# A change to a kernel

A Trainium2 kernel in Tile for eight cores. Each change is traced through the code before it is run; then its result is given, and at the end why.

## The inputs

From the reference program:

~~~python
kernel_name = 'mk_macaron_d1_jaxref_r4_27bbfe'
~~~

The reference program's inputs, by name, type and shape, before any split over the cores:

~~~text
L0_attn_hidden_states: bfloat16 [2, 1024, 512]
L0_attn_Wq: bfloat16 [512, 1024]
L0_attn_Wk: bfloat16 [512, 1024]
L0_attn_Wv: bfloat16 [512, 2048]
L0_attn_Wg: bfloat16 [512, 2048]
L0_attn_Ws: bfloat16 [512, 1024]
L0_attn_Wo: bfloat16 [2048, 512]
L0_attn_g_norm_weight: bfloat16 [128]
L0_ffn_w_router: bfloat16 [2, 512]
L0_ffn_w_fc: bfloat16 [2, 2048, 512]
L0_ffn_w_proj: bfloat16 [2, 512, 2048]
~~~

## The kernel

This version passes the check below. Parts that the changes do not touch are left out, as marked.

~~~python
from concourse import mybir
import concourse.bass as bass
from concourse.libnrt import PhysicalAddress
from concourse.replica_groups import get_dma_mask_from_physical, logical_to_physical_core_id
F32 = mybir.dt.float32
# ... lines 6 to 11 stand in the diff
CORES = ("core_a", "core_b", "hbm")
GROUPS = [list(range(8))]
def input_shard_spec():
    return {
        "L0_attn_hidden_states": ("core_a", None, None),
        "L0_attn_Wq": (None, CORES),
        "L0_attn_Wk": (None, CORES),
        "L0_attn_Wv": (None, CORES),
        "L0_attn_Wg": (None, CORES),
        "L0_attn_Ws": (None, CORES),
    }
def kernel(tc, ins, outs):
    nc = tc.nc
    PS = bass.MemoryType.PSUM
    x_d = ins["L0_attn_hidden_states"]
    out_d = outs[0]
    with (
        tc.sbuf_pool(name="const", bufs=1) as const,
        tc.sbuf_pool(name="wts", bufs=1) as wts,
        tc.sbuf_pool(name="acts", bufs=1) as acts,
        tc.sbuf_pool(name="small", bufs=3) as small,
    ):
        x_sb = acts.tile([128, 2, 512], BF, name="x_sb")
        x_v = x_d[0, :, :].rearrange("(t q p) d -> q p t d", t=2, q=4)
        for arm in tc.SwitchCoreId([mybir.EngineType.SP]):
            nc.sync.dma_start(out=x_sb[:], in_=x_v[arm.logical % 4])
        wr = const.tile([1, 1024], BF, name="wr")
        nc.scalar.dma_start(out=wr[:], in_=ins["L0_ffn_w_router"][:, :].flatten().unsqueeze(0))
        wfc = wts.tile([128, 2, 4, 2048], BF, name="wfc")
        wpj = wts.tile([128, 2, 16, 512], BF, name="wpj")
        for e, lo, n in ((0, 0, 1024), (0, 1024, 1024), (1, 0, 2048)):
            nc.sync.dma_start_transpose(wfc[:, e, :, lo:lo + n], ins["L0_ffn_w_fc"][e, lo:lo + n, :])
        for e, dh, lo, n in ((0, 0, 0, 2048), (1, 0, 0, 2048), (0, 1, 0, 2048), (1, 1, 0, 1024), (1, 1, 1024, 1024)):
            nc.sync.dma_start_transpose(wpj[:, e, lo // 128:(lo + n) // 128, dh * 256:dh * 256 + 256], ins["L0_ffn_w_proj"][e, dh * 256:dh * 256 + 256, lo:lo + n])
        gw_b = const.tile([128, 1], BF, name="gw_b")
        nc.sync.dma_start(out=gw_b[:], in_=ins["L0_attn_g_norm_weight"][:].unsqueeze(1))
        wA = wts.tile([128, 4, 896], BF, name="wA")
        for nm, lo, w in (("Ws", 512, 128), ("Wq", 768, 128), ("Wk", 640, 128), ("Wv", 0, 256), ("Wg", 256, 256)):
            nc.sync.dma_start(out=wA[:, :, lo:lo + w], in_=ins["L0_attn_" + nm][:, :].rearrange("(k p) c -> p k c", p=128))
        wo = wts.tile([128, 16, 512], BF, name="wo")
        ident = const.tile([128, 128], BF, name="ident")
        ones = const.tile([128, 128], BF, name="ones")
        tri = const.tile([128, 128], BF, name="tri")
        sign = const.tile([1, 2, 128], BF, name="sign")
        nc.vector.memset(sign[:, 0, :], -1.0)
        nc.vector.memset(sign[:, 1, :], 1.0)
        zeros = const.tile([128, 128], BF, name="zeros")
        nc.gpsimd.memset(zeros[:], 0.0)
        mhalf = const.tile([128, 8], F32, name="mhalf")
        nc.vector.memset(ones[:], 1.0)
        nc.vector.memset(mhalf[:], -0.5)
        nc.gpsimd.affine_select(out=tri[:], in_=ones[:], pattern=[[1, 128]], compare_op=ALU.is_ge, fill=0.0, base=0, channel_multiplier=-1)
        nc.gpsimd.affine_select(out=ident[:], in_=tri[:], pattern=[[-1, 128]], compare_op=ALU.is_ge, fill=0.0, base=0, channel_multiplier=1)
        bds = [const.tile([128, 2, 2, 192], BF, name=f"bd{i}") for i in range(3)]
        for t_ in bds:
            nc.gpsimd.memset(t_[:], 0.0)
        mask4 = const.tile([128, 4, 128], BF, name="mask4")
        gw = const.tile([128, 1], F32, name="gw")
        wdiff = const.tile([128, 512], F32, name="wdiff")
        def late_constants():
            for i in range(4):
# ... lines 73 to 91 stand in the diff
        nb = acts.tile([128, 2], F32, name="nb")
        rs = acts.tile([128, 2], F32, name="rs")
        ve = acts.tile([128, 2], F32, name="ve")
        dl = acts.tile([128, 2], F32, name="dl")
        dc = acts.tile([128, 2], F32, name="dc")
        m1 = acts.tile([128, 2], BF, name="m1")
        xn = acts.tile([128, 2, 512], BF, name="xn")
        junk = acts.tile([128, 512], BF, name="junk")
        x1 = acts.tile([128, 2, 512], F32, name="x1")
        x2 = acts.tile([128, 2, 512], F32, name="x2")
        def rsqrt(out, in_, n):
            nc.gpsimd.tensor_tensor(out=out, in0=in_, in1=mhalf[:, 0:n], op=ALU.pow)
        def keep_warm(n, scratch, rhs):
            for _ in range(n):
                nc.tensor.matmul(scratch, ident[:], rhs, start=True, stop=True, skip_group_check=True)
        def stats(src, t, st=None, bias=True):
            if st is None:
                st = small.tile([128, 6], F32, name="st")[:]
                nc.vector.bn_stats(out=st, in_=src[:, t, :])
            nc.vector.bn_aggr(out=mv[:, t, :], in_=st)
            nc.vector.tensor_scalar(out=ve[:, t:t + 1], in0=mv[:, t, 1:2], scalar1=1e-5, scalar2=None, op0=ALU.add)
            rsqrt(rs[:, t:t + 1], ve[:, t:t + 1], 1)
            if not bias:
                return
            nc.gpsimd.tensor_scalar(out=nb[:, t:t + 1], in0=mv[:, t, 0:1], scalar1=rs[:, t:t + 1], scalar2=-1.0, op0=ALU.mult, op1=ALU.mult)
        def layernorm_T(src, t, psum):
            nc.vector.tensor_scalar(out=xn[:, t, :], in0=src[:, t, :], scalar1=mv[:, t, 0:1], scalar2=rs[:, t:t + 1], op0=ALU.subtract, op1=ALU.mult)
            tp = psum[:].rearrange("p j (k t) -> p (j k) t", k=2)
            for k in range(4):
                nc.tensor.transpose(tp[:, k, :], xn[:, t, k * 128:(k + 1) * 128], ident[:])
            if t == 0:
                nc.scalar.copy(xnT[t][:], tp)
            else:
                nc.vector.tensor_copy(xnT[t][:], tp)
        def route(src, t):
            stats(src, t, bias=(t == 0))
            choose(src, t)
        def choose(src, t):
            nc.vector.tensor_tensor_reduce(out=junk[:], in0=src[:, t, :], in1=wdiff[:], scale=1.0, scalar=0.0, op0=ALU.mult, op1=ALU.add, accum_out=dl[:, t:t + 1])
            nc.vector.scalar_tensor_tensor(out=dc[:, t:t + 1], in0=mv[:, t, 0:1], scalar=wsum[:], in1=dl[:, t:t + 1], op0=ALU.mult, op1=ALU.subtract)
            nc.vector.tensor_scalar(out=m1[:, t:t + 1], in0=dc[:, t:t + 1], scalar1=0.0, scalar2=None, op0=ALU.is_lt)
            if t == 0:
# ... lines 134 to 140 stand in the diff
                tc.sbuf_pool(name="ffn_one", bufs=1) as f1,
            ):
                yT = [pacc.tile([128, 2, 256], F32, name=f"yT{h}") for h in range(2)]
                P = f1.tile([128, 2, 256], BF, name="P")
                PT = f1.tile([128, 2, 256], BF, name="PT")
                pos = f1.tile([128, 2, 3], F32, name="pos")
                cf = f1.tile([128, 2], F32, name="cf")
# ... lines 148 to 158 stand in the diff
                    for t in range(2):
                        nc.vector.tensor_scalar(out=sel[:, t, 0:n], in0=iota[:, bass.ds(lo, n)], scalar1=pos[:, t, bass.ds(e, 1)], scalar2=None, op0=ALU.is_equal)
                def gather_cols(pool, sel, n, dstT):
                    for g in range(2):
                        xp = pool.tile([128, 2, 256], F32, name="hp")
                        for k in range(2):
                            d = (2 * g + k) * 128
                            for t in range(2):
                                nc.tensor.matmul(xp[:, k, 0:n], xn[:, t, d:d + 128], sel[:, t, 0:n], start=(t == 0), stop=(t == 1))
                        (nc.scalar.copy if g == 0 else nc.vector.tensor_copy)(dstT[:, 2 * g:2 * g + 2, 0:n], xp[:, :, 0:n])
                def up(pool, sb, xs, e, s, n, a):
                    for q in range(2):
                        hp = pool.tile([128, 2, 256], F32, name="hp")
                        for m in range(2):
                            d = s * 512 + (2 * q + m) * 128
                            for k in range(4):
                                nc.tensor.matmul(hp[:, m, 0:n], wfc[:, bass.ds(e, 1), k, bass.ds(d, 128)].rearrange("p o h -> p (o h)"), xs[:, k, 0:n], start=(k == 0), stop=(k == 3))
                        o = slice(2 * q, 2 * q + 2)
                        hl = sb.tile([128, 2, n], BF, name="hl")
                        h2 = sb.tile([128, 2, n], BF, name="h2")
                        nc.scalar.activation(hl[:], hp[:, :, 0:n], AF.Relu)
                        nc.vector.tensor_add(h2[:], hp[:, :, 0:n], hl[:])
                        if q == 0 or src is x_sb:
                            last = nc.vector.tensor_mul(a[:, o, :], h2[:], h2[:])
                        else:
                            nc.gpsimd.tensor_tensor(out=a[:, o, :], in0=h2[:], in1=h2[:], op=ALU.mult)
                    return last
                def down(a, e, s, lo, n, half, last=False):
                    for m in range(4):
                        for k in range(2):
                            d = half * 256 + k * 128
                            nc.tensor.matmul(yT[half][:, k, bass.ds(lo, n)], wpj[:, bass.ds(e, 1), bass.ds(s * 4 + m, 1), d:d + 128].rearrange("p e o d -> p (e o d)"), a[:, m, :], start=False, stop=(last and m == 3), skip_group_check=True)
                with (
                    tc.psum_pool(name="ffn_h", bufs=4) as ph,
                    tc.psum_pool(name="ffn_tp", bufs=1) as ptp,
                    tc.manual_schedule(engines={mybir.EngineType.PE, mybir.EngineType.DVE}),
                ):
                    for h in range(2):
                        nc.tensor.matmul(yT[h][:].rearrange("p k s -> p (k s)"), zeros[:], zeros[:].unsqueeze(1).broadcast_to([128, 4, 128]), start=True, stop=False, skip_group_check=True)
                    warm_n, warm_rhs = warm
                    scratch = ptp.tile([128, 512], F32, name="scratch")
                    keep_warm(warm_n[0], scratch[:], warm_rhs)
                    cp = ptp.tile([128, 4], F32, name="cp")
                    nc.tensor.matmul(cp[:, 2:3], ones[:], m1[:, 0:1], start=True, stop=False)
                    nc.tensor.matmul(cp[:, 2:3], ones[:], m1[:, 1:2], start=False, stop=True)
                    nc.tensor.matmul(cp[:, 0:1], tri[:], m1[:, 0:1], start=True, stop=True)
                    nc.tensor.matmul(cp[:, 1:2], tri[:], m1[:, 1:2], start=True, stop=False)
# ... lines 206 to 243 stand in the diff
                        tc.psum_pool(name="ffr_h", bufs=4) as phr,
                        tc.sbuf_pool(name="ffr_sb", bufs=2) as rsb,
# ... lines 246 to 258 stand in the diff
                            up(phr, rsb, xr, e, s, REST, ar)
                            for h in range(2):
                                down(ar, e, s, lo, REST, h)
                a_all = f1.tile([128, 2, 16, CAP], BF, name="a_all")
# ... lines 263 to 275 stand in the diff
                            pt = ph.tile([128, 2, 256], BF, name="hp")
                            for j in range(2):
                                for t in range(2):
                                    nc.tensor.transpose(pt[:, j, t * 128:(t + 1) * 128], P[:, t, j * 128:(j + 1) * 128], ident[:])
                            ab = small.tile([128, 2], F32, name="ab")
                            en = small.tile([128, 2], F32, name="en")
                            with tc.issue_after(last.ins):
                                nc.vector.tensor_copy(PT[:], pt[:])
                                nc.vector.scalar_tensor_tensor(out=ab[:], in0=dc[:], scalar=-1.0, in1=dc[:], op0=ALU.mult, op1=ALU.min)
                                nc.vector.tensor_mul(ab[:], ab[:], rs[:])
# ... lines 286 to 294 stand in the diff
                        for j in range(2):
                            nc.tensor.transpose(yp[:, j, k * 128:(k + 1) * 128], ysT[h][:, k, j * 128:(j + 1) * 128], ident[:])
                    nc.scalar.copy(ys[h][:], yp[:])
                def unsort(py, h, yp, sends):
                    yos = [py.tile([128, 256], F32, name=f"yo{h}{t}") for t in range(2)]
                    for t, yo in enumerate(yos):
                        for j in range(2):
                            nc.tensor.matmul(yo[:], PT[:, j, t * 128:(t + 1) * 128], ys[h][:, j, :], start=(j == 0), stop=(j == 1))
                    after = [done(h, t, yp, yos[1][:]) if sends else iter(()) for t in range(2)]
                    for t, yo in enumerate(yos):
                        nc.vector.scalar_tensor_tensor(out=dst(t, h), in0=yo[:], scalar=cf[:, t:t + 1], in1=src[:, t, h * 256:h * 256 + 256], op0=ALU.mult, op1=ALU.add)
# ... lines 306 to 332 stand in the diff
            ET = att.tile([128, 8, 2, 128], BF, name="ET")
            rzs = [att.tile([128, 4, 256], F32, name=f"rz{g}") for g in range(2)]
            rzbs = [att.tile([128, 4, 256], BF, name=f"rzb{g}") for g in range(2)]
            def xtile(c, b, k):
                return xg[c // 4][:, b * 4 + c % 4, k, :]
            def xpair(c2, b, k):
                r = b * 4 + (c2 % 2) * 2
                return xg[c2 // 2][:, r:r + 2, k, :]
            with (
                tc.psum_pool(name="pp", bufs=1) as pp,
                tc.psum_pool(name="pset", bufs=2) as pset,
                tc.psum_pool(name="pa", bufs=1) as pa,
                tc.sbuf_pool(name="w2", bufs=2) as w2,
                tc.sbuf_pool(name="pr", bufs=2) as pr,
                tc.sbuf_pool(name="s4", bufs=4) as s4,
            ):
                P, S = {}, {}
                turn = [0]
                def bank(which=None):
                    turn[0] = 1 - turn[0] if which is None else which % 2
                    return f"ps{turn[0]}"
                ecum = [att.tile([128, 256], F32, name=f"ecum{i}") for i in range(2)]
                zs = {}
                th0 = s4.tile([128, 1], F32, name="th0")
                def front_s(c2):
                    sp = pp.tile([128, 2, 2, 128], F32, name=bank())
                    for c in (2 * c2, 2 * c2 + 1):
                        for b in range(2):
                            for k in range(4):
                                nc.tensor.matmul(sp[:, c % 2, b, :], xtile(c, b, k), wA[:, k, 512:640], start=(k == 0), stop=(k == 3))
                    sc_ = w2.tile([128, 512], F32, name="sc_")
                    nc.vector.tensor_scalar(out=sc_[:], in0=sp[:].rearrange("p c b f -> p (c b f)"), scalar1=32.0, scalar2=-32.0, op0=ALU.min, op1=ALU.max)
                    S["E"] = nc.scalar.activation(E[:, 2 * c2:2 * c2 + 2, :, :].rearrange("p c b f -> p (c b f)"), sc_[:], AF.Exp).ins
                def front_z(c2):
                    if c2 % 2 == 0:
                        zs[c2 // 2] = pset.tile([128, 2, 512], F32, name="set")
                    zp = zs[c2 // 2][:, c2 % 2, :].rearrange("p (c f) -> p c f", c=2)
                    tp = pa.tile([128, 2, 2, 128], BF, name="ov")
                    for c in (2 * c2, 2 * c2 + 1):
                        Ec = E[:, c, :, :].rearrange("p b f -> p (b f)")
                        nc.tensor.matmul(zp[:, c % 2, :], tri[:], Ec, start=True, stop=(c == 0))
                        if c > 0:
                            Ep = E[:, c - 1, :, :].rearrange("p b f -> p (b f)")
                            if c == 1:
                                nc.vector.tensor_copy(ecum[1][:], Ep)
                                eb_ap = Ep
                            else:
                                eb = w2.tile([128, 256], BF, name="eb")
                                nc.vector.tensor_add(ecum[c % 2][:], ecum[(c - 1) % 2][:], Ep)
                                nc.vector.tensor_copy(eb[:], ecum[c % 2][:])
                                eb_ap = eb[:]
                            nc.tensor.matmul(zp[:, c % 2, :], ones[:], eb_ap, start=False, stop=True)
                        for b in range(2):
                            nc.tensor.transpose(tp[:, c % 2, b, :], E[:, c, b, :], ident[:])
                    nc.vector.tensor_copy(ET[:, 2 * c2:2 * c2 + 2, :, :], tp[:])
                def log_z(g):
                    nc.scalar.activation(rzs[g][:].rearrange("p c f -> p (c f)"), zs[g][:].rearrange("p c f -> p (c f)"), AF.Ln)
                def inverse_z(g):
                    nc.scalar.activation(rzs[g][:], rzs[g][:], AF.Exp, scale=-1.0)
                    nc.gpsimd.tensor_copy(rzbs[g][:], rzs[g][:])
                stp = pa.tile([128, 512], F32, name="stp")[:, 0:384].rearrange("p (b f) -> p b f", b=2)
                mask_h = mask4[:].rearrange("p (h b) t -> p h (b t)", h=2)
                def proj_alloc(c2):
                    P[c2] = [pr.tile([128, 2, 2, 128], BF, name=nm) for nm in ("qT", "kT")]
                def proj(x_of, lo, w, name):
                    ps = pp.tile([128, 2, 256], F32, name=name)
                    for b in range(2):
                        for k in range(4):
                            l, r = x_of(b, k), wA[:, k, lo:lo + w]
                            if w == 128:
                                l, r = r, l
                            nc.tensor.matmul(ps[:, b, :], l, r, start=(k == 0), stop=(k == 3))
                        yield ps
                def qk_out(c2, which, ps, early=False):
                    o_ap, i_ap = P[c2][which][:].rearrange("p c b t -> p b c t"), ps[:].rearrange("p b (c t) -> p b c t", c=2)
                    sc = (0.125, 1.0)[which]
                    if early:
                        nc.vector.tensor_scalar(out=o_ap, in0=i_ap, scalar1=sc, scalar2=None, op0=ALU.mult)
                    else:
                        nc.scalar.activation(o_ap, i_ap, AF.Copy, scale=sc)
                def proj_qk(c2, which, name):
                    return proj(lambda b, k: xpair(c2, b, k), (768, 640)[which], 128, name)
# ... lines 415 to 425 left out
                def g_out(ci):
                    G = S[ci]["G"] = s4.tile([128, 2, 256], BF, name="G")
                    nc.vector.scalar_tensor_tensor(out=G[:], in0=S[ci]["th"][:], scalar=1.0, in1=S[ci]["gps"][:], op0=ALU.add, op1=ALU.mult)
# ... lines 429 to 441 left out
                def state_copy(ci):
                    sts = S.setdefault(ci, {})["sts"] = bds[ci % 3]
                    nc.scalar.copy(sts[0:64, :, 0, :], stp[0:64, :, :])
                    nc.scalar.copy(sts[64:128, :, 1, :], stp[64:128, :, :])
# ... lines 446 to 461 left out
                def stage_a2(ci):
                    d = S[ci]
                    okp = d["ps"][:, 0, 256:512]
                    for b in range(2):
                        if ci > 0:
                            nc.tensor.matmul(okp[:, b * 128:b * 128 + 128], d["q"][:, b, :], d["sts"][:, b, :, 0:64], start=True, stop=False, skip_group_check=True)
                        for h in range(2):
                            nc.tensor.matmul(okp[:, b * 128 + h * 64:b * 128 + h * 64 + 64], d["a1s"][:, 2 * h + b, :], E[:, ci, b, hs[h]], start=(ci == 0), stop=True, skip_group_check=True)
                def scores_max(ci):
# ... lines 471 to 474 left out
                    nc.vector.tensor_reduce(out=mx[:], in_=ok[:], axis=AX.X, op=ALU.max)
# ... lines 476 to 505 left out
                def scores_sum(ci):
                    d = S[ci]
                    sm = d["sm"] = s4.tile([128, 4], F32, name="sm")
                    nc.vector.reduce_sum(out=sm[:], in_=d["ex"][:], axis=AX.X)
                def stage_b2(ci):
# ... lines 511 to 513 left out
                    for b in range(2):
                        if ci > 0:
                            nc.tensor.matmul(ov[:, 2 * b:2 * b + 2, :], uT[:, b, :], d["sts"][:, b, :, 64:192], start=True, stop=False, skip_group_check=True)
                        for h in range(2):
                            nc.tensor.matmul(ov[:, 2 * b + h, :], a2s[:, 2 * h + b, :], d["V"][:, b, h * 128:(h + 1) * 128], start=(ci == 0), stop=True, skip_group_check=True)
                def squares(ci, lo, hi):
                    d = S[ci]
                    if lo == 0:
                        d["ms"] = s4.tile([128, 4], F32, name="ms")
                    sq = w2.tile([128, 128], BF, name="sq")
                    for i in range(lo, hi):
# ... lines 525 to 529 left out
                def norm(ci):
# ... lines 531 to 533 left out
                    nc.vector.scalar_tensor_tensor(out=s2[:], in0=sm[:], scalar=1e-5, in1=sm[:], op0=ALU.mult, op1=ALU.mult)
                    nc.vector.scalar_tensor_tensor(out=s2[:], in0=d["ms"][:], scalar=1.0 / 128, in1=s2[:], op0=ALU.mult, op1=ALU.add)
                    f = d["f"] = s4.tile([128, 4], F32, name="f")
                    rsqrt(f[:], s2[:], 4)
                    if ci < 6:
                        dg = d["dg"] = w2.tile([128, 4, 128], BF, name="dg")
                        nc.gpsimd.tensor_tensor(out=dg[:], in0=ident[:].unsqueeze(1).broadcast_to([128, 4, 128]), in1=f[:].unsqueeze(2).broadcast_to([128, 4, 128]), op=ALU.mult)
                def stage_c(ci, name):
# ... lines 542 to 545 left out
                    for i in range(4):
                        if ci >= 6:
                            nc.vector.tensor_scalar(out=d["dg"][:, i, :], in0=ident[:], scalar1=d["f"][:, i:i + 1], scalar2=None, op0=ALU.mult)
                        nc.tensor.matmul(to[:, i // 2, i % 2, :], d["og"][:, i, :], d["dg"][:, i, :], start=True, stop=True)
                    nc.scalar.activation(oT[ci // 4][:].rearrange("p (b s) h t -> p b s h t", b=2)[:, :, ci % 4, :, :], to[:], AF.Copy, scale=gw[:])
                def early_qk(which):
                    *_, ps = proj_qk(0, which, bank())
                    qk_out(0, which, ps)
                proj_alloc(0)
                with tc.manual_schedule(engines={mybir.EngineType.Activation}):
# ... lines 556 to 575 left out
                EN = mybir.EngineType
                gps = None
                with tc.manual_schedule(engines={EN.PE}):
# ... lines 579 to 643 left out
                with tc.manual_schedule(engines={EN.PE, EN.DVE, EN.Activation}):
# ... lines 645 to 664 left out
                with tc.manual_schedule(engines={EN.PE}):
                    keep_warm(5, scratch[:], S[7]["og"][:].rearrange("p i v -> p (i v)"))
        def body(cc):
            with tc.psum_pool(name="pw", bufs=1) as pw:
                wp = pw.tile([128, 512], F32, name="wp")
                for e in range(2):
                    nc.tensor.matmul(wp[:], sign[0:1, e, :], wr[0:1, e * 512:e * 512 + 512], start=(e == 0), stop=(e == 1))
                nc.scalar.activation(wdiff[:], wp[:], AF.Copy, accum_out=wsum[:])
            route(x_sb, 0)
            sx = dl[:, 1:2]
            nc.scalar.activation(x2[:, 0, :], x_sb[:, 1, :], AF.Copy, accum_out=sx)
            nc.gpsimd.tensor_scalar(out=nb[:, 1:2], in0=sx, scalar1=-1.0 / 512, scalar2=None, op0=ALU.mult)
            nc.scalar.activation(x2[:, 1, :], x_sb[:, 1, :], AF.Square, bias=nb[:, 1:2], accum_out=mv[:, 1, 1:2])
            nc.gpsimd.tensor_scalar(out=mv[:, 1, 0:1], in0=sx, scalar1=1.0 / 512, scalar2=None, op0=ALU.mult)
            nc.gpsimd.tensor_scalar(out=ve[:, 1:2], in0=mv[:, 1, 1:2], scalar1=1.0 / 512, scalar2=1e-5, op0=ALU.mult, op1=ALU.add)
            rsqrt(rs[:, 1:2], ve[:, 1:2], 1)
            choose(x_sb, 1)
            sts = [const.tile([128, 2, 6], F32, name=f"sts{t}") for t in range(2)]
            def send_x(h, t, yp, scratch):
                nc.vector.bn_stats(out=sts[t][:, h, :], in_=x1[:, t, h * 256:h * 256 + 256])
                if h == 0:
                    return
                stats(x1, t, sts[t][:], False)
                yield
                layernorm_T(x1, t, yp[t])
                inc = cc.remote_dma_broadcast_einops(xg[t][:].rearrange("p r k t -> p r (k t)"), xnT[t][:].rearrange("p k t -> p (k t)"), remote_sem=cc.sems[t], repeat="R p f -> S p R f")
                cc.wait_inc(cc.sems[t], inc, acquire=[xg[t][:]])
                if t == 1:
                    keep_warm(16, scratch, xn[:, 1, 0:256])
            ffn(x_sb, lambda t, h: x1[:, t, h * 256:h * 256 + 256], send_x, ((3, 3), x_sb[:, 0, :]))
            def a2a(t):
                inc = cc.remote_dma_broadcast_einops(oR[t][:].rearrange("p r h t -> p r (h t)"), oT[t][:].rearrange("p s h t -> p s (h t)"), remote_sem=cc.sems[2 + t], rearrange="R p S f -> S p R f")
                cc.wait_inc(cc.sems[2 + t], inc, acquire=[oR[t][:]])
            def wo_tile(t, psum, name):
                po = psum.tile([128, 512], F32, name=name)
                def some(lo, hi):
                    for f in range(lo, hi):
                        nc.tensor.matmul(po[:], oR[t][:, f // 2, f % 2, :], wo[:, f, :], start=(f == 0), stop=(f == 15))
                    if hi == 16:
                        nc.vector.tensor_add(x2[:, t, :], x1[:, t, :], po[:])
                        route(x2, t)
                return some
            with tc.sbuf_pool(name="att", bufs=1) as att:
                attention(att, xg, oT, a2a, wo_tile)
            with (
                tc.psum_pool(name="pwo", bufs=1) as pwo,
                tc.manual_schedule(engines={mybir.EngineType.PE, mybir.EngineType.DVE}),
            ):
                dl1, st1 = sts[0][:, 0, 0:2], sts[1][:]
                for h in range(2):
                    hc = slice(h * 256, h * 256 + 256)
                    po = pwo.tile([128, 256], F32, name=f"po{h}")
                    for f in range(16):
                        nc.tensor.matmul(po[:], oR[1][:, f // 2, f % 2, :], wo[:, f, hc], start=(f == 0), stop=(f == 15))
                    nc.vector.tensor_add(x2[:, 1, hc], x1[:, 1, hc], po[:])
                    nc.vector.bn_stats(out=st1[:, h, :], in_=x2[:, 1, hc])
                    if h == 1:
                        stats(x2, 1, st1)
                    nc.vector.tensor_tensor_reduce(out=junk[:, hc], in0=x2[:, 1, hc], in1=wdiff[:, hc], scale=1.0, scalar=0.0, op0=ALU.mult, op1=ALU.add, accum_out=dl1[:, h:h + 1])
                nc.vector.scalar_tensor_tensor(out=dc[:, 1:2], in0=mv[:, 1, 0:1], scalar=wsum[:], in1=dl1[:, 0:1], op0=ALU.mult, op1=ALU.subtract)
                nc.vector.tensor_tensor(out=m1[:, 1:2], in0=dc[:, 1:2], in1=dl1[:, 1:2], op=ALU.is_lt)
                nc.scalar.activation(xn[:, 1, :], x2[:, 1, :], AF.Identity, scale=rs[:, 1:2], bias=nb[:, 1:2])
            def send_y(h):
                nc.sync.dma_start(out=o_v[h, 0, :, :, 0, :].rearrange("t p d -> p t d"), in_=y[h][:])
                pieces = ((0, 2),) if h == 0 else ((0, 1), (1, 2))
                send_parts(h, pieces)
                for piece in pieces:
                    store(h, *piece)
            def landing(h, t0, t1):
                buf = xg[h][:].rearrange("p r k t -> p (r k t)")[:, t0 * 2048:t1 * 2048]
                return buf.rearrange("p (r t d) -> p r t d", r=8, d=256)
            def send_parts(h, pieces):
                for arm in tc.SwitchCoreId([mybir.EngineType.Pool]):
                    node, r = arm.node_id_4, arm.logical % 8
                    phys = [logical_to_physical_core_id(arm.logical - r + i, node) for i in range(8)]
                    masks = [get_dma_mask_from_physical(p, phys[0]) for p in phys]
                    to = PhysicalAddress.from_phys(phys[0], node_id=node)
                    for t0, t1 in pieces:
                        sem, dst = cc.sems[4 + h + t0], landing(h, t0, t1)
                        if r == 0:
                            cc.wait_inc(sem, sum(bin(m).count("1") for m in masks[1:]), acquire=[dst.rearrange("p r t d -> p (r t d)")])
                        else:
                            cc.remote_dma(dst[:, r, :, :].rearrange("p t d -> p (t d)"), y[h][:, t0:t1, :].rearrange("p t d -> p (t d)"), remote_sem=sem, pid=to.pnc, routing_id=to.rid, dma_engine_mask=masks[r])
            def store(h, t0, t1):
                for b in range(2):
# ... lines 750 to 756 stand in the diff
        y = [acts.tile([128, 2, 256], BF, name=f"y{h}") for h in range(2)]
        o_v = out_d[:, :, :].rearrange("b (t q p) (h d) -> h b t p q d", t=2, q=4, h=2)
        with tc.collective(replica_groups=GROUPS, shared_outs=[xg[0][:], xg[1][:], oR[0][:], oR[1][:]], sems=7) as cc:
            body(cc)
~~~

## The check

Each version is built for the chip and then run in the instruction-level simulator with its race detector on. The run must end, and the outputs must be finite and agree with the reference within bounds. A version can fail by a data race, a semaphore race, a deadlock, NaN or inf, wrong values, a read of memory that it has not written, or a refusal by the build. The simulator fills memory that was never written with NaN and refuses most reads of bytes that still belong to an earlier tile. Tile gives a tile its slot at its first write; tiles of one tag take their slots in the order in which the code first writes them, while other ready work may be reordered; a deadlock over slots is found when the kernel is built.

## Change 1, to the kernel above

~~~diff
--- before.py
+++ after.py
@@ -6,6 +6,7 @@
 BF = mybir.dt.bfloat16
 I32 = mybir.dt.int32
 CAP = 160
+AHEAD = 2
 AF = mybir.ActivationFunctionType
 ALU = mybir.AluOpType
 AX = mybir.AxisListType
@@ -73,19 +74,16 @@
                 nc.gpsimd.tensor_copy(mask4[:, i, :], tri[:])
             nc.gpsimd.tensor_scalar(out=gw[:], in0=gw_b[:], scalar1=0.5, scalar2=None, op0=ALU.mult)
         iota = const.tile([128, 256], BF, name="iota")
-        itok = const.tile([128, 2, 3], F32, name="itok")
+        itok = const.tile([128, 2, 2], F32, name="itok")
         thr = const.tile([128, 1], F32, name="thr")
         nc.vector.memset(thr[:], float((CAP - 128) ** 2) + 0.5)
-        flip = const.tile([128, 2, 2], F32, name="flip")
-        nc.vector.memset(flip[:, 0, 0:1], -2.0)
-        nc.vector.memset(flip[:, 0, 1:2], 255.0)
-        nc.vector.memset(flip[:, 1, 0:1], 1.0)
-        nc.vector.memset(flip[:, 1, 1:2], 0.0)
+        steps = const.tile([128, 3], F32, name="steps")
+        for i in range(3):
+            nc.vector.memset(steps[:, i:i + 1], 16.0 - 16.0 * i)
         wsum = const.tile([128, 1], F32, name="wsum")
         nc.gpsimd.iota(iota[:], pattern=[[1, 256]], base=0, channel_multiplier=0, allow_small_or_imprecise_dtypes=True)
         nc.gpsimd.iota(itok[:, :, 0], pattern=[[128, 2]], base=0, channel_multiplier=1, allow_small_or_imprecise_dtypes=True)
         nc.vector.tensor_scalar(out=itok[:, :, 1], in0=itok[:, :, 0], scalar1=-1.0, scalar2=-768.0, op0=ALU.mult, op1=ALU.add)
-        nc.vector.tensor_scalar(out=itok[:, :, 2], in0=itok[:, :, 0], scalar1=-1.0, scalar2=256.0, op0=ALU.mult, op1=ALU.add)
         late_constants()
         xnT = [acts.tile([128, 4, 128], BF, name=f"xnT{t}") for t in range(2)]
         mv = acts.tile([128, 2, 2], F32, name="mv")
@@ -134,7 +132,7 @@
                 nc.scalar.activation(xn[:, t, :], src[:, t, :], AF.Identity, scale=rs[:, t:t + 1], bias=nb[:, t:t + 1])
             else:
                 nc.vector.tensor_scalar(out=xn[:, t, :], in0=src[:, t, :], scalar1=mv[:, t, 0:1], scalar2=rs[:, t:t + 1], op0=ALU.subtract, op1=ALU.mult)
-        def ffn(src, dst, done, warm, late=None, major=False):
+        def ffn(src, dst, done, warm, late=None, narrow=False):
             with (
                 tc.psum_pool(name="ffn_acc", bufs=1) as pacc,
                 tc.sbuf_pool(name="ffn_sb", bufs=3) as fsb,
@@ -148,11 +146,9 @@
                 over = f1.tile([128, 1], I32, name="over")
                 who = f1.tile([128, 1], I32, name="who")
                 xs = [f1.tile([128, 4, CAP], BF, name=f"xs{e}") for e in range(2)]
-                ns = (CAP, 128 if major else CAP)
-                los = (0, 256 - ns[1])
-                mj = f1.tile([128, 1], F32, name="mj")
-                fl = f1.tile([128, 2], F32, name="fl")
-                q = f1.tile([128, 2], F32, name="q")
+                los = (0, 256 - CAP)
+                arm_i = f1.tile([128, 1], I32, name="arm_i")
+                above = f1.tile([128, 3], F32, name="above")
                 t1 = f1.tile([128, 2], F32, name="t1")
                 t2 = f1.tile([128, 1], F32, name="t2")
                 def select(sel, e, lo, n):
@@ -206,38 +202,25 @@
                     nc.tensor.matmul(cp[:, 1:2], ones[:], m1[:, 0:1], start=False, stop=True)
                     keep_warm(warm_n[1], scratch[:], warm_rhs)
                     sel = [fsb.tile([128, 2, CAP], BF, name="sel") for e in range(2)]
-                    if major:
-                        nc.vector.tensor_mul(t1[:], m1[:], itok[:, :, 2])
-                        nc.vector.tensor_scalar(out=t2[:], in0=cp[:, 2:3], scalar1=-128.0, scalar2=None, op0=ALU.add)
-                        nc.vector.tensor_scalar(out=who[:], in0=t2[:], scalar1=0.0, scalar2=None, op0=ALU.is_gt)
-                        nc.vector.tensor_scalar(out=mj[:], in0=t2[:], scalar1=0.0, scalar2=None, op0=ALU.is_gt)
-                        first = nc.values_load(who[0:1, 0:1], min_val=0, max_val=1, skip_runtime_bounds_check_because="a comparison gives 0 or 1")
-                        tc.switch_hint({e: first for e in mybir.ALL_ENGINES}, 2, "first_expert")
-                        nc.vector.scalar_tensor_tensor(out=fl[:], in0=flip[:, 0, :], scalar=mj[:], in1=flip[:, 1, :], op0=ALU.mult, op1=ALU.add)
-                        nc.vector.tensor_scalar(out=q[:], in0=m1[:], scalar1=mj[:], scalar2=None, op0=ALU.not_equal)
-                        nc.vector.tensor_sub(pos[:, :, 0], itok[:, :, 0], cp[:, 0:2])
-                        nc.vector.tensor_add(pos[:, :, 0], pos[:, :, 0], t1[:])
-                        nc.vector.tensor_scalar(out=pos[:, :, 2], in0=pos[:, :, 0], scalar1=fl[:, 0:1], scalar2=fl[:, 1:2], op0=ALU.mult, op1=ALU.add)
-                        nc.vector.scalar_tensor_tensor(out=pos[:, :, 0], in0=q[:], scalar=-1024.0, in1=pos[:, :, 2], op0=ALU.mult, op1=ALU.add)
-                        select(sel[0], 0, 0, CAP)
-                        for t in range(2):
-                            nc.vector.tensor_scalar(out=sel[1][:, t, 0:ns[1]], in0=iota[:, los[1]:256], scalar1=-1024.0, scalar2=pos[:, t, 0:1], op0=ALU.add, op1=ALU.is_equal)
-                    else:
-                        nc.vector.tensor_mul(t1[:], m1[:], itok[:, :, 1])
-                        nc.vector.tensor_sub(pos[:, :, 2], itok[:, :, 0], cp[:, 0:2])
-                        nc.vector.scalar_tensor_tensor(out=pos[:, :, 0], in0=m1[:], scalar=1024.0, in1=pos[:, :, 2], op0=ALU.mult, op1=ALU.add)
-                        select(sel[0], 0, los[0], CAP)
-                        nc.vector.scalar_tensor_tensor(out=pos[:, :, 1], in0=t1[:], scalar=1024.0, in1=pos[:, :, 2], op0=ALU.add, op1=ALU.add)
-                        select(sel[1], 1, los[1], CAP)
-                        nc.vector.tensor_scalar(out=t2[:], in0=cp[:, 2:3], scalar1=-128.0, scalar2=None, op0=ALU.add)
+                    nc.vector.tensor_mul(t1[:], m1[:], itok[:, :, 1])
+                    nc.vector.tensor_sub(pos[:, :, 2], itok[:, :, 0], cp[:, 0:2])
+                    nc.vector.scalar_tensor_tensor(out=pos[:, :, 0], in0=m1[:], scalar=1024.0, in1=pos[:, :, 2], op0=ALU.mult, op1=ALU.add)
+                    select(sel[0], 0, los[0], CAP)
+                    nc.vector.scalar_tensor_tensor(out=pos[:, :, 1], in0=t1[:], scalar=1024.0, in1=pos[:, :, 2], op0=ALU.add, op1=ALU.add)
+                    select(sel[1], 1, los[1], CAP)
+                    nc.vector.tensor_scalar(out=t2[:], in0=cp[:, 2:3], scalar1=-128.0, scalar2=None, op0=ALU.add)
                     nc.vector.scalar_tensor_tensor(out=over[:], in0=t2[:], scalar=t2[:], in1=thr[:], op0=ALU.mult, op1=ALU.is_gt)
-                    if not major:
-                        nc.vector.tensor_scalar(out=who[:], in0=t2[:], scalar1=0.0, scalar2=None, op0=ALU.is_gt)
+                    nc.vector.tensor_scalar(out=who[:], in0=t2[:], scalar1=0.0, scalar2=None, op0=ALU.is_gt)
+                    if narrow:
+                        nc.vector.tensor_scalar(out=above[:], in0=steps[:], scalar1=t2[:], scalar2=None, op0=ALU.is_gt)
+                        nc.vector.tensor_reduce(out=arm_i[:], in_=above[:], op=ALU.add, axis=mybir.AxisListType.X)
                     if late is not None:
                         late()
                     for e in range(2):
-                        gather_cols(ph, sel[e], ns[e], xs[e])
+                        gather_cols(ph, sel[e], CAP, xs[e])
                     ov = nc.values_load(over[0:1, 0:1], min_val=0, max_val=1, skip_runtime_bounds_check_because="a comparison gives 0 or 1")
+                    if narrow:
+                        which = nc.values_load(arm_i[0:1, 0:1], min_val=0, max_val=3, skip_runtime_bounds_check_because="a sum of 3 comparisons")
                 with tc.If(ov > 0):
                     REST = 256 - CAP
                     with (
@@ -246,13 +229,10 @@
                         tc.sbuf_pool(name="ffr_one", bufs=1) as r1,
                     ):
                         xr = r1.tile([128, 4, REST], BF, name="xr")
-                        if major:
-                            e, lo, col = first, CAP, 0
-                        else:
-                            e = nc.values_load(who[0:1, 0:1], min_val=0, max_val=1, skip_runtime_bounds_check_because="a comparison gives 0 or 1")
-                            lo, col = CAP - e * CAP, e
+                        e = nc.values_load(who[0:1, 0:1], min_val=0, max_val=1, skip_runtime_bounds_check_because="a comparison gives 0 or 1")
+                        lo = CAP - e * CAP
                         selr = rsb.tile([128, 2, REST], BF, name="selr")
-                        select(selr, col, lo, REST)
+                        select(selr, e, lo, REST)
                         gather_cols(phr, selr, REST, xr)
                         with tc.For_i(0, 4) as s:
                             ar = rsb.tile([128, 4, REST], BF, name="ar")
@@ -263,13 +243,15 @@
                 ysT = [f1.tile([128, 2, 256], BF, name=f"ysT{h}") for h in range(2)]
                 ys = [f1.tile([128, 2, 256], BF, name=f"ys{h}") for h in range(2)]
                 blocks = [(i, s) for i in range(2) for s in range(4)]
-                def all_up(ph, experts):
-                    for i, s in blocks:
-                        last = up(ph, fsb, xs[i], experts[i], s, ns[i], a_all[:, i, 4 * s:4 * s + 4, 0:ns[i]])
+                def window(e, tops):
+                    return slice(0, tops[0]) if e == 0 else slice(CAP - tops[1], CAP)
+                def all_up(ph, these, tops):
+                    for i, s in these:
+                        w = window(i, tops)
+                        last = up(ph, fsb, xs[i][:, :, w], i, s, tops[i], a_all[:, i, 4 * s:4 * s + 4, w])
                         if (i, s) == (0, 2):
                             with tc.issue_after(last.ins):
-                                if not major:
-                                    nc.vector.tensor_tensor(out=pos[:, :, 2], in0=pos[:, :, 0], in1=pos[:, :, 1], op=ALU.min)
+                                nc.vector.tensor_tensor(out=pos[:, :, 2], in0=pos[:, :, 0], in1=pos[:, :, 1], op=ALU.min)
                                 for t in range(2):
                                     nc.vector.tensor_scalar(out=P[:, t, :], in0=iota[:], scalar1=pos[:, t, 2:3], scalar2=None, op0=ALU.is_equal)
                         if (i, s) == (1, 2):
@@ -286,9 +268,10 @@
                                 nc.scalar.activation(en[:], ab[:], AF.Exp)
                                 nc.vector.tensor_scalar(out=cf[:], in0=en[:], scalar1=1.0, scalar2=8.0, op0=ALU.add, op1=ALU.mult)
                                 nc.vector.reciprocal(cf[:], cf[:])
-                def accumulate(h, these, experts):
+                def accumulate(h, these, tops):
                     for i, s in these:
-                        down(a_all[:, i, 4 * s:4 * s + 4, 0:ns[i]], experts[i], s, los[i], ns[i], h, i == 1 and s == 3)
+                        w = window(i, tops)
+                        down(a_all[:, i, 4 * s:4 * s + 4, w], i, s, los[i] + w.start, tops[i], h, i == 1 and s == 3)
                 def to_slots(h, yp):
                     nc.scalar.copy(ysT[h][:], yT[h][:])
                     for k in range(2):
@@ -306,27 +289,30 @@
                         next(after[t], None)
                     for rest in after:
                         next(rest, None)
-                def all_blocks(experts, sends):
+                def all_blocks(ups, tops, sends):
                     with tc.manual_schedule(engines={mybir.EngineType.PE}):
                         with tc.psum_pool(name="ffn_h2", bufs=6) as ph:
-                            all_up(ph, experts)
+                            all_up(ph, ups, tops)
                         with tc.psum_pool(name="ffn_y", bufs=1) as py:
                             yp = [py.tile([128, 2, 256], BF, name=f"yp{h}") for h in range(2)]
-                            accumulate(0, blocks, experts)
-                            accumulate(1, blocks[:1], experts)
+                            accumulate(0, blocks, tops)
+                            accumulate(1, blocks[:1], tops)
                             to_slots(0, yp[0])
-                            accumulate(1, blocks[1:3], experts)
+                            accumulate(1, blocks[1:3], tops)
                             unsort(py, 0, yp, sends)
-                            accumulate(1, blocks[3:], experts)
+                            accumulate(1, blocks[3:], tops)
                             to_slots(1, yp[1])
                             unsort(py, 1, yp, sends)
-                if major:
-                    for i in tc.Switch(first, 2, hint="first_expert"):
-                        all_blocks((i, 1 - i), False)
+                if narrow:
+                    tc.switch_hint({e: which for e in mybir.ALL_ENGINES}, 4, "slots")
+                    with tc.manual_schedule(engines={mybir.EngineType.PE}), tc.psum_pool(name="ffn_h1", bufs=6) as ph:
+                        all_up(ph, blocks[:AHEAD], (CAP, CAP))
+                    for i in tc.Switch(which, 4, hint="slots"):
+                        all_blocks(blocks[AHEAD:], (112 + 16 * i, 160 - 16 * i), False)
                     for h in range(2):
                         done(h)
                 else:
-                    all_blocks((0, 1), True)
+                    all_blocks(blocks, (CAP, CAP), True)
         def attention(att, xg, oT, a2a, wo_tile):
             hs = [slice(0, 64), slice(64, 128)]
             E = att.tile([128, 8, 2, 128], BF, name="E")
@@ -750,7 +736,7 @@
                     lo = 1 if b == 0 else 0
                     for t in range(t0, t1):
                         nc.sync.dma_start(out=o_v[h, b, t, :, lo:4, :], in_=landing(h, t0, t1)[:, 4 * b + lo:4 * b + 4, t - t0, :])
-            ffn(x2, lambda t, h: y[h][:, t, :], send_y, ((3, 3), oR[1][:, 0:2, :, :].rearrange("p r h t -> p (r h t)")), lambda: nc.vector.tensor_sub(dc[:, 1:2], dc[:, 1:2], sts[0][:, 0, 1:2]), major=True)
+            ffn(x2, lambda t, h: y[h][:, t, :], send_y, ((3, 3), oR[1][:, 0:2, :, :].rearrange("p r h t -> p (r h t)")), lambda: nc.vector.tensor_sub(dc[:, 1:2], dc[:, 1:2], sts[0][:, 0, 1:2]), narrow=True)
         xg = [acts.tile([128, 8, 4, 128], BF, name=f"xg{t}") for t in range(2)]
         oT = [acts.tile([128, 8, 2, 128], BF, name=f"oT{t}") for t in range(2)]
         oR = [acts.tile([128, 8, 2, 128], BF, name=f"oR{t}") for t in range(2)]
~~~

### Trace

1. The diff, hunk by hunk.
 - Constants: `AHEAD = 2`; `itok` loses column 2; `flip` goes; `steps` [128,3] F32 is memset to 16, 0, -16.
 - `ffn` signature: `major` becomes `narrow`. `mj`, `fl`, `q` and `ns` go; `arm_i` I32 [128,1] and `above` F32 [128,3] come; `los` is (0, 96) in both layers.
 - Selection: both layers use the two-sided layout through `pos`; `narrow` adds a compare, a reduce and a `values_load`.
 - Overflow: `e` and `lo` are always loaded at run time.
 - `all_up`, `accumulate`: sliced by `window(e, tops)`; these touch `xs`, `a_all`, `yT` and tag `hp`.
 - Tail: new PSUM pool `ffn_h1` with 6 buffers, two blocks before the Switch, then a four-arm Switch.
 - Call: `narrow=True`.

2. Do removed names have live readers? `itok[:, :, 2]` was read only under `if major`, which is gone. `flip`, `mj`, `fl`, `q`, `ns` and `first` have no reader in the new diff text. `who` is still written, now unconditionally, before the overflow block loads it. The new `steps` is fully written: `steps[:, i:i + 1]` for i = 0, 1, 2.

3. Positions. `cp[:, 0:2]` is the inclusive count of expert-1 tokens. For an expert-0 token, `pos[:, :, 2]` is its token index minus that count, so slots run upward from 0. For an expert-1 token, `t1` = -itok - 768, and adding 1024 and `pos[:, :, 2]` gives 256 - count: 255, 254 and so on. The wrong expert's value lies outside 0..255: expert-0 tokens get at least 1024 in column 1; expert-1 tokens get at least 1023 in column 0 (token 0 with count 1). The later `min` of columns 0 and 1 therefore picks the right slot. `pos[:, :, 2]` is overwritten only after both columns were made from it, with a recorded dependency.

4. Does the arm cover the tokens? With t2 = n1 - 128 and n0 = 128 - t2, `above` counts how many of 16, 0, -16 exceed t2.
 - t2 < -16: 3, tops (160, 112). n1 is below 112; n0 up to 160 fits.
 - t2 = -16: -16 > -16 is false, so 2, tops (144, 128). n0 = 144 and n1 = 112 fit. At t2 = -1, n0 = 129 and n1 = 127 fit.
 - t2 = 0: 1, tops (128, 144). Both counts are 128. At t2 = 15, n0 = 113 and n1 = 143 fit.
 - t2 = 16: 0, tops (112, 160). n0 = 112 and n1 = 144 fit; at t2 = 32, n1 = 160 fits.
 Every boundary falls on the inclusive side, so no token is dropped.

5. Beyond 32 in size, `over` is true because t2 squared exceeds 1024.5. For expert 0, `lo` = 160 and 96 slots remain; arm 3 covers 0..159. For expert 1, `lo` = 0 and the rest is slots 0..95; arm 0 covers 96..255 for it, and n0 < 96 fits within 112. `select(selr, e, lo, REST)` reads the column of the overflowing expert, and both columns are now written.

6. Do windows read bytes never written? Expert 0 uses columns 0..top0 of `xs[0]`; expert 1 uses columns CAP-top1..160 of `xs[1]`. `gather_cols(ph, sel[e], CAP, xs[e])` fills all 160. For arm 0, `a_all[:, 0, 0:8, 0:160]` comes from the ahead blocks and `accumulate` reads 0:112 of it; blocks (0,2) and (0,3) write and read 0:112; the four expert-1 blocks write and read 0:160. For arm 3, expert 1 writes and reads 48:160. Each read is a subset of a write.

7. Do destinations line up? `los[i] + w.start` for expert 1 with top 112 is 96 + 48 = 144, width 112, ending at 256. With top 160 it is 96, ending at 256. Both fit the [128, 2, 256] accumulator. `a[:, m, :]` has width `tops[i]`, equal to the output width. `xs[i][:, :, w]` followed by `xs[:, k, 0:n]` has n equal to the window width. Overlap of the experts' windows is harmless: unselected columns are zero, so relu and square give zero, added onto a bank opened with `zeros`.

8. PSUM accumulation. One start matmul spans all 512 columns of each `yT`, and every later one has `start=False`. The Trainium skill says that such a write adds where the bit is set, and the opening write set it on every column. The narrower columns remain within that opening write.

9. PSUM space. `yT` holds two banks for the life of `ffn`. `ffn_h` and `ffn_tp` (4 + 2) close, `ffr_h` closes, then `ffn_h1` takes 6, making 8. It closes before `ffn_h2` takes 6 in an arm. The ahead blocks first write four `hp` tiles, within six slots, so none waits for a later release. Their readers are the Relu and the `tensor_add`, which do not depend on anything in the Switch. Reuse of those banks is ordered by the tile releases.

10. Does splitting `blocks` lose a trigger? `blocks[:2]` is (0,0), (0,1); the triggers (0,2) and (1,2) sit in `blocks[2:]`, so each arm writes `P`, `PT` and `cf` once. In layer two `last` is the q = 0 DVE multiply, so it is bound there as well. `accumulate` still walks all eight blocks. `stop` falls at (1,3), the last.

11. Control. `which` is loaded on the engines before the If and used afterwards; its bounds 0..3 match the sum of three comparisons. Each core may take a different arm, but the arms hold no sends in layer two (`sends` False) and `done(h)` comes after the Switch. No cross-core wait can be skipped. More values are live across the overflow loop than in layer one (one extra); the printed lines do not show the register budget.

12. New operands. The compare has F32 input and `t2` as F32 pointer scalar, SBUF throughout. The reduce takes F32 [128,3] to I32 [128,1] on DVE along the free axis, within partitions. Sums 0..3 are exact in FP32 before conversion. Might the builder call an add-reduce into I32 a low-precision accumulation? The output is four bytes wide, not a 16-bit float; the Trainium skill's int32 rejection concerns the accumulator-read instruction, a different one. It does not say what the builder checks on this reduce, so a doubt stays.

13. `hl` and `h2` vary in width, 112 to 160; a tag is sized to its largest tile, still 160. SBUF: `flip`, `mj`, `fl`, `q` and an `itok` column leave, while `steps`, `above` and `arm_i` enter; growth is nil or small.

14. Layer one calls `all_blocks(blocks, (CAP, CAP), True)`: windows 0:160 for both, los 0 and 96, as before the diff.

15. Weighing. Arithmetic, coverage and initialisation close. The riskiest new access is the windowed read of `a_all`, closed by `w = window(i, tops)` being used both for the write and the read, with the ahead blocks covering the full width. The leftover risk is a build refusal of the I32 reduce. A pass is forecast.

Verdict before the run: it passes the check (chance of passing: 74 in 100).

### Result

The version was refused by the build.

~~~text
ValueError: Not accumulating in float32! This might be a precision bug. Fix or silence `with nc.allow_low_precision(reason=...):`
~~~

## Trying a fix

Step 12 left this open as its doubt. The message's "Not accumulating in float32!" fits `nc.vector.tensor_reduce(out=arm_i[:], ...)`, the added add-reduce, whose output `arm_i` is I32. The sum needs an F32 output, then a separate conversion, because `values_load` takes the integer tile.

~~~diff
--- before.py
+++ after.py
@@ -149,4 +149,5 @@
                 los = (0, 256 - CAP)
                 arm_i = f1.tile([128, 1], I32, name="arm_i")
+                arm_f = f1.tile([128, 1], F32, name="arm_f")
                 above = f1.tile([128, 3], F32, name="above")
                 t1 = f1.tile([128, 2], F32, name="t1")
@@ -214,5 +215,6 @@
                     if narrow:
                         nc.vector.tensor_scalar(out=above[:], in0=steps[:], scalar1=t2[:], scalar2=None, op0=ALU.is_gt)
-                        nc.vector.tensor_reduce(out=arm_i[:], in_=above[:], op=ALU.add, axis=mybir.AxisListType.X)
+                        nc.vector.tensor_reduce(out=arm_f[:], in_=above[:], op=ALU.add, axis=mybir.AxisListType.X)
+                        nc.vector.tensor_copy(arm_i[:], arm_f[:])
                     if late is not None:
                         late()
~~~

The reduce now adds three F32 comparisons into F32 `arm_f`, and the copy converts an exact 0, 1, 2 or 3 into `arm_i`, so arm choice is unchanged. The new tile costs four bytes of data per partition, and Tile orders the copy after the reduce. The refusal came while the kernel was being built, so the four-arm Switch, its registers and the `ffn_h1` pool may still hide a fault. A pass is more likely than not. Chance of passing: 82 in 100.

The patched version passed the check.

The run confirms that summing into F32 `arm_f` and copying to I32 `arm_i` satisfies the build, and that no second fault stops the check; the patched version was not run on a chip. The patch cures the fault for the check without silencing it. It adds one small DVE copy on the way to `which`, and gives up no part of the change. The choice among four arms stays.

## Why change 1 failed

The rule is the builder's own: an additive `tensor_reduce` must write float32 unless low precision is explicitly allowed. Before the change, the printed I32 flags `over` and `who` came from elementwise compares, which add nothing up, so the rule had nothing to refuse there. Nothing numerical was wrong: the Trainium skill's page on VectorE gives FP32 arithmetic, exact for integers below 2^24.

On a chip. The build refuses this version, so no program exists and nothing reaches a chip.

The trace in hindsight. Step 12 reached the right line and asked the right question, then leaned the wrong way: "The output is four bytes wide, not a 16-bit float". That reading goes by width, while the rule goes by the type float32. The printed `reduce_sum` writes the F32 tile `sm`, so it gave no precedent for an integer output. Step 15 named the refusal as "The leftover risk" and still forecast a pass.

Steps 3, 4 and 7 hold, and the patched version passes with their positions, arm coverage and offsets unchanged.

To carry over. When a change adds an additive reduction outside `nc.allow_low_precision`, check that its output tile is float32 itself, not merely four bytes wide; where an integer is needed, sum into float32 and convert in a separate instruction, even where the sum is exact.
